# A change to a kernel

A Trainium2 kernel in Tile for eight cores. Each change is traced through the code before it is run; then its result is given, and at the end why.

## The inputs

From the reference program:

~~~python
kernel_name = 'mk_recurrent_d1_jaxref_r8_d90832'
~~~

The reference program's inputs, by name, type and shape, before any split over the cores:

~~~text
L0_attn_hidden_states: bfloat16 [8, 512, 128]
L0_attn_Wq: bfloat16 [128, 128]
L0_attn_bq: bfloat16 [128]
L0_attn_Wk: bfloat16 [128, 128]
L0_attn_bk: bfloat16 [128]
L0_attn_Wv: bfloat16 [128, 128]
L0_attn_bv: bfloat16 [128]
L0_attn_Wo: bfloat16 [384, 128]
L0_attn_bo: bfloat16 [128]
L0_attn_Wg: bfloat16 [128, 3]
L0_attn_bg: bfloat16 [3]
L0_attn_Wc: bfloat16 [512, 128]
L0_attn_bc: bfloat16 [128]
L0_attn_Ws: bfloat16 [128, 1]
L0_attn_bs: bfloat16 [1]
L0_ffn_Wq: bfloat16 [1024, 128]
L0_ffn_keys: bfloat16 [8, 32, 2, 64]
L0_ffn_W_down: bfloat16 [8192, 128]
L0_ffn_W_up: bfloat16 [8192, 128]
~~~

## The kernel

This version passes the check below. Lines that stand in the diff are not repeated here, as marked.

~~~python
import numpy as np
# ... lines 2 to 8 stand in the diff
    logical_to_physical_core_id,
)
F = mybir.dt.float32
B = mybir.dt.bfloat16
H = mybir.dt.float16
A = mybir.AluOpType
AF = mybir.ActivationFunctionType
X = mybir.AxisListType.X
SCALE = float(1.0 / np.sqrt(8.0))
# ... lines 18 to 23 stand in the diff
    rows = [(2, 2), (2, 3), (2, 4), None, None, None, (4, 2), (3, 2), (3, 3)]
    rows += [(0, j) for j in range(16)]
    rows += [(i, 0) for i in range(1, 16)] + [None]
    rows += [(1, j) for j in range(1, 8)] + [None] * 3 + [(i, 1) for i in range(7, 1, -1)]
    assert len(rows) == NE
    return rows
def constants():
    tri = (np.arange(128)[:, None] < np.arange(128)[None, :]).astype(np.float16)
    iota = np.broadcast_to(np.arange(1, 65, dtype=np.float16), (128, 64))
    sel = np.zeros((256, NE), np.float16)
    for e, ij in enumerate(candidates()):
        if ij is not None:
            sel[ij[0] * 16 + ij[1], e] = 1.0
    sel = sel.reshape(2, 128, NE).transpose(1, 0, 2).reshape(128, 2 * NE)
    return np.concatenate([tri, iota, sel], axis=1)
def window_mask():
    w = np.arange(4)[:, None]
    q = np.arange(128)[None, :]
    k = np.arange(80)[None, :]
    ind = (q // 32 == w).astype(np.float32)
    msk = np.where((k >= 16 * w) & (k < 16 * w + 32), 0.0, -1.0e30).astype(np.float32)
    return np.concatenate([ind, msk], axis=1)
def kernel(tc, ins, outs):
    nc = tc.nc
    out = outs[0]
    x = ins["L0_attn_hidden_states"]
    g = lambda n: ins["L0_attn_" + n]
    wdn, wup, wqf, keys = (ins["L0_ffn_" + n] for n in ("W_down", "W_up", "Wq", "keys"))
    ctab = constants()
    NCST = ctab.shape[1]
    cst = nc.inline_tensor(ctab, name="cst")
# ... lines 55 to 61 stand in the diff
        def T(name, shape, dt):
# ... lines 63 to 68 stand in the diff
            out=xs[:].rearrange("p (a b) d -> p a (b d)", a=2),
            in_=x[0].rearrange("(a p b) d -> p a (b d)", a=2, b=2),
        )
        keyn = T("keyn", [128, 2, 128], B)
        nc.sync.dma_start(
            out=keyn[:], in_=keys[:, :, :, :].rearrange("(a h) k p d -> (h k) a (p d)", a=2)
        )
        wqr = T("wqr", [64, 8, 2, 128], B)
        wq_v = wqf[:, :].rearrange("(p h e s) k -> p e h (s k)", p=2, h=8, s=2)
        for p in range(2):
            nc.sync.dma_start(
                out=wqr[32 * p : 32 * p + 32].rearrange("e h s k -> e h (s k)"), in_=wq_v[p]
            )
        cs = T("cs", [128, NCST], H)
        nc.sync.dma_start(out=cs[:], in_=cst[:, :])
        wa = T("wa", [128, 3, 128], B)
        for i, n in enumerate(("Wq", "Wk", "Wv")):
            nc.sync.dma_start(out=wa[:, i, :], in_=g(n)[:, :])
        wdr = T("wdr", [128, 2, 128], B)
        nc.sync.dma_start(out=wdr[:], in_=wdn[0:256, :].rearrange("(c r) d -> r c d", c=2))
        wur = T("wur", [128, 2, 128], B)
        nc.sync.dma_start(out=wur[:], in_=wup[0:256, :].rearrange("(c r) d -> r c d", c=2))
        wo = T("wo", [128, 3, 128], B)
        nc.sync.dma_start(out=wo[:], in_=g("Wo")[:, :].rearrange("(c d) k -> d c k", c=3))
        wc = T("wc", [128, 4, 128], B)
        nc.sync.dma_start(out=wc[:], in_=g("Wc")[:, :].rearrange("(c d) k -> d c k", c=4))
# ... lines 95 to 118 stand in the diff
        mv = T("mv", [128, 4, 2], F)
        lv = T("lv", [128, 4], F)
# ... lines 121 to 136 stand in the diff
            for b in range(2):
                mm(xt_ps[:, b, :], xnh[:, 2 * a + b, :], idh, start=True, stop=True)
# ... lines 139 to 184 stand in the diff
                mm(
                    s_ps[:].rearrange("q k p h -> q (k p h)"),
                    xtile(c),
                    mh[:].rearrange("q k p h -> q (k p h)"),
# ... lines 189 to 198 stand in the diff
        nc.gpsimd.memset(ws2[:, 1:2], 1.0)
        wmb = T("wmb", [4, 208], B)
# ... lines 201 to 214 stand in the diff
        sc_ps = bank("sc_ps", [128, 512])
        for c in range(4):
            mm(
                sc_ps[:, 128 * c : 128 * c + 128],
                ncol[:, c : c + 1].to_broadcast([128, 128]),
                idf[:],
                start=True,
                stop=True,
            )
        lg = T("lg", [128, 4], F)
# ... lines 225 to 243 stand in the diff
            ioh.unsqueeze(1).to_broadcast([128, 4, 64]),
# ... lines 245 to 346 stand in the diff
        wt = T("wt", [128, 3, 128], B)
        nc.scalar.copy(wt[:], wt_ps[:])
        av_ps = bank("av_ps", [128, 512])
        wo_f = wo[:].rearrange("d c k -> d (c k)")
        mm(av_ps[:, 0:128], wt[:, 0, :], wt[:, 1, :], start=True, stop=True)
        mm(av_ps[:, 128:512], wt[:, 2, :], wo_f, start=True, stop=True)
        av = T("av", [128, 512], H)
        nc.scalar.copy(av[:], av_ps[:])
        qa = av[:, 0:128]
        vo_w = lambda i: av[:, 128 + 128 * i : 256 + 128 * i]
        cb_ps = bank("cb_ps", [128, 512])
        mm(cb_ps[:, 384:385], wt[:, 1, :], bcol[:, 0:1], start=True, stop=True)
        mm(cb_ps[0:1, 0:384], bcol[:, 2:3], wo_f, start=True, stop=True)
        cq = T("cq", [128, 1], F)
        nc.scalar.copy(cq[:], cb_ps[:, 384:385])
        bvo = T("bvo", [1, 384], H)
        nc.scalar.copy(bvo[:], cb_ps[0:1, 0:384])
        g_ps = bank("g_ps", [128, 4, 3])
        for c in range(4):
            mm(g_ps[:, c, :], ones[0:1, :], brow[:, 128:131], start=True, stop=False)
            mm(g_ps[:, c, :], xth[:, 128 * c : 128 * c + 128], wg[:], start=False, stop=True)
# ... lines 368 to 375 stand in the diff
        sm = T("sm", [128, 12], F)
        nc.gpsimd.memset(sm[:], 1.0)
        nc.gpsimd.tensor_scalar(sm[:, 5:9], gsum[:], 1e-6, None, A.add)
        q_ps = bank("q_ps", [128, 512])
        mm(q_ps[:, 0:272], qa, xth[:, 0:272], start=True, stop=True)
        qw = T("qw", [128, 16, 32], H)
        act(qw[:, :, 0:16], q_ps[:, 0:256].rearrange("d (w i) -> d w i", i=16), AF.Identity, bias=cq[:])
        act(qw[:, :, 16:32], q_ps[:, 16:272].rearrange("d (w i) -> d w i", i=16), AF.Identity, bias=cq[:])
        xc_ps = bank("xc_ps", [128, 512])
        for r in range(4):
            mm(
                xc_ps[:, 0:128],
                wc[:, r, :],
                xth[:].rearrange("d (n r) -> d r n", r=4)[:, r, :],
                start=(r == 0),
                stop=(r == 3),
            )
        xc = T("xc", [128, 128], H)
        act(xc[:], xc_ps[:, 0:128], AF.Identity, bias=bcf[:])
# ... lines 395 to 429 stand in the diff
        mm(vc_ps[:], ones[0:1, :], bvo[:, 0:128], start=True, stop=False)
# ... lines 431 to 441 stand in the diff
        ptt(fac[:, 4:5], rc[:, 4:5], gn[:, 0:1], A.mult)
        for i, (lo, n) in enumerate(cuts):
            act(pg[:, lo : lo + n], pr[:, lo : lo + n], AF.Identity, scale=fac[:, i : i + 1])
        pt_ps = bank("pt_ps", [128, 640], H)
        for i in range(4):
            nc.tensor.transpose(pt_ps[0:80, 128 * i : 128 * i + 128], pg[:, 80 * i : 80 * i + 80], idh)
        nc.tensor.transpose(pt_ps[:, 512:640], pg[:, 320:448], idh)
        pt = T("pt", [128, 704], H)
        nc.scalar.copy(pt[0:80, 0:512], pt_ps[0:80, 0:512])
        nc.scalar.copy(pt[:, 512:640], pt_ps[:, 512:640])
        xq_ps = bank("xq_ps", [128, 512])
        for c in range(4):
            mm(xq_ps[:, 0:64], xnh[:, c, :], sel[:, c, :], start=(c == 0), stop=(c == 3))
        xq = T("xq", [128, 64], H)
        nc.scalar.copy(xq[:], xq_ps[:, 0:64])
        mm(xq_ps[:, 64:128], qa, xq[:], start=True, stop=True)
        qs = T("qs", [128, 64], H)
        act(qs[:], xq_ps[:, 64:128], AF.Identity, bias=cq[:])
        mm(xq_ps[0:64, 128:192], qs[:], xq[:], start=True, stop=True)
        mm(xq_ps[0:64, 256:384], ones[0:1, 0:64], bvo[:, 128:256], start=True, stop=False)
# ... lines 462 to 474 stand in the diff
        nc.tensor.transpose(ps2[:], pg[0:64, 448:512], idh[0:64, 0:64])
        nc.scalar.copy(pt[0:64, 640:704], ps2[:])
        y_t = [bank(f"y_ps{a}", [128, 2, 128]) for a in range(2)]
        even = lambda lo, n, rows: pt[0:rows, lo : lo + n].rearrange("k (p b) -> k b p", b=2)
        for c in (2, 3, 0, 1):
            a, b = c // 2, c % 2
            o = y_t[a][:, b, :]
            if b == 0:
                bo2 = brow[:, 0:128].unsqueeze(1).to_broadcast([1, 2, 128])
                mm(y_t[a][:], ones[0:1, :], bo2, start=True, stop=False, **kw)
            mm(o, xtile(c), idh, start=False, stop=False, **kw)
            for s in range(2):
                gi = 2 * a + s
                mm(
                    y_t[a][64 * s : 64 * s + 64, b, :], even(128 * gi, 128, 80)[:, b, :], vw[:, gi, :],
                    start=False, stop=(s == 1 and c == 3), **kw,
                )
            if a == 0:
                mm(y_t[a][0:64, b, :], even(512, 128, 128)[:, b, :], vc[:], start=False, stop=False, **kw)
        for b in range(2):
            mm(y_t[0][0:32, b, :], even(640, 64, 64)[:, b, :], vs[:], start=False, stop=(b == 1), **kw)
        s1 = T("s1", [128, 4], F)
        s2 = T("s2", [128, 4], F)
        rs2 = T("rs2", [128, 4], F)
        nb2 = T("nb2", [128, 4], F)
        var2 = T("var2", [128, 4], F)
        sh = T("sh", [128, 4, 128], H)
        pts = nc.gpsimd.tensor_scalar
        for a in (1, 0):
            sl = slice(2 * a, 2 * a + 2)
            for c in (2 * a, 2 * a + 1):
                y = y_t[a][:, c % 2, :]
                act(junk[:, 0:128], y, AF.Identity, accum_out=s1[:, c : c + 1])
                act(junk[:, 128:256], y, AF.Square, accum_out=s2[:, c : c + 1])
            pts(s1[:, sl], s1[:, sl], -1.0 / 128, None, A.mult)
            pts(s2[:, sl], s2[:, sl], 1.0 / 128, 4e-6, A.mult, A.add)
            ptt(var2[:, sl], s1[:, sl], s1[:, sl], A.mult)
            ptt(var2[:, sl], s2[:, sl], var2[:, sl], A.subtract)
            ptt(rs2[:, sl], var2[:, sl], half[:, sl], A.pow)
            ptt(nb2[:, sl], s1[:, sl], rs2[:, sl], A.mult)
            for c in (2 * a, 2 * a + 1):
                act(
# ... lines 517 to 542 stand in the diff
            vtt(at[:], wt_acc[:], gv[:, b : b + n, :], A.mult)
            f_ps = bank(f"f_ps{k}", [128, n, 128])
            for cc in range(n):
# ... lines 546 to 551 stand in the diff
            vtt(res[:], v[:], xs[:, sl, :], A.add)
            return res
        def send(cc, k, c0, n, res):
            sem = cc.sems[k]
            a, b = c0 // 2, c0 % 2
            ov = out[:, 256 * a : 256 * a + 256, :].rearrange("r (p b) d -> p r b d", b=2)[:, :, b : b + n, :]
            for arm in tc.SwitchCoreId([mybir.EngineType.Pool, mybir.EngineType.SP], n=128):
                rank = arm.logical % 8
                first = arm.logical - rank
                phys = [
                    logical_to_physical_core_id(first + r, arm.node_id_4, trn_type="TRN2") for r in range(8)
                ]
                pa = PhysicalAddress.from_phys(phys[0], node_id=arm.node_id_4)
                cc.remote_dma(
                    every[k][:, rank, :, :],
                    res[:],
                    remote_sem=sem,
                    dma_engine_mask=get_dma_mask_from_physical(int(arm) % 128, phys[0]),
                    pid=pa.pnc,
                    routing_id=pa.rid,
                )
                if rank == 0:
                    total = sum(bin(get_dma_mask_from_physical(p, phys[0])).count("1") for p in phys)
                    cc.wait_inc(sem, total, acquire=[every[k][:]])
                    nc.sync.dma_start(
                        out=ov.rearrange("p r b d -> p r (b d)") if n == 2 else ov[:, :, 0, :],
                        in_=every[k][:].rearrange("p r b d -> p r (b d)"),
                    )
# ... lines 580 to 600 stand in the diff
~~~

## The check

Each version is built for the chip and then run in the instruction-level simulator with its race detector on. The run must end, and the outputs must be finite and agree with the reference within bounds. A version can fail by a data race, a semaphore race, a deadlock, NaN or inf, wrong values, a read of memory that it has not written, or a refusal by the build. The simulator fills memory that was never written with NaN and refuses most reads of bytes that still belong to an earlier tile. Tile gives a tile its slot at its first write; tiles of one tag take their slots in the order in which the code first writes them, while other ready work may be reordered; a deadlock over slots is found when the kernel is built. The race detector takes semaphore waits and drains, with what follows from them, as order. Queue order serves between TensorE's matmuls and transposes, except in the row-tile case below; on another engine it does not order a compute instruction's write after an earlier compute instruction's read, whatever the distance. It also counts as data races, when nothing orders them, two engines on one PSUM bank and 32-partition quadrant, reads included; two matmuls from different row tiles of one tiling mode into one bank and quadrant; and two Pool instructions in which different Q7 cores both read or both write the same 16 partitions, the cores being counted from each operand's start partition. A wait on an engine's compute instruction covers its earlier compute instructions. Most reads of SBUF or PSUM bytes last written under another tensor's name are refused, padding included.

## Change 1, to the kernel above

~~~diff
--- before.py
+++ after.py
@@ -2,7 +2,6 @@
 import concourse.bass as bass
 import concourse.tile as tile
 from concourse import mybir
-from concourse.masks import make_identity
 from concourse.libnrt import (
     PhysicalAddress,
     get_dma_mask_from_physical,
@@ -18,6 +17,7 @@
 PAD = -60000.0
 NE = 57
 E0, A0, B0, V0, U0, NR = 32, 41, 57, 73, 89, 105
+FILL = [4, 14, 2, 2, 4, 10, 8, 10, 4, 1, 12]
 def input_shard_spec():
     return {"L0_attn_hidden_states": (("core_a", "core_b", "hbm"), None, None)}
 def candidates():
@@ -55,7 +55,11 @@
     wmk = nc.inline_tensor(window_mask(), name="wmk")
     mm = nc.tensor.matmul
     act = nc.scalar.activation
-    vtt = nc.vector.tensor_tensor
+    class Pinned:
+        def __getattr__(self, name):
+            return lambda *a, **k: tc.keep_in_program_order(getattr(nc.vector, name)(*a, **k))
+    V = Pinned()
+    vtt = V.tensor_tensor
     with tc.tile_pool(name="sb", bufs=1) as sb, tc.tile_pool(
         name="ps", bufs=8, space=bass.MemoryType.PSUM
     ) as psp:
@@ -63,6 +67,7 @@
             return sb.tile(shape, dt, name=name)
         def bank(name, shape, dt=F):
             return psp.tile(shape, dt, name=name, tag="bank")
+        kw = dict(skip_group_check=True)
         nc.scalar.preload_act_table_set("natural_log_exp_and_others")
         xs = T("xs", [128, 4, 128], B)
         nc.sync.dma_start(
@@ -95,24 +100,32 @@
         wm = T("wm", [4, 208], F)
         nc.sync.dma_start(out=wm[:], in_=wmk[:, :])
         epsc = T("epsc", [128, 1], F)
-        nc.vector.memset(epsc[:], 1e-5)
+        V.memset(epsc[:], 1e-5)
         ones = T("ones", [128, 128], H)
-        nc.vector.memset(ones[:], 1.0)
+        V.memset(ones[:], 1.0)
         idt = T("idt", [128, 128], H)
-        make_identity(nc, idt[:])
+        V.memset(idt[:], 0.0)
+        pin = tc.keep_in_program_order
+        one = nc.gpsimd.to_reg(1.0)
+        pin(
+            nc.gpsimd.affine_select(
+                out=idt[:], in_=idt[:], compare_op=A.not_equal, fill=one, base=0,
+                pattern=[[-1, 128]], channel_multiplier=1,
+            )
+        )
         idh = idt[:]
         half = T("half", [128, 4], F)
-        nc.vector.memset(half[:], -0.5)
+        V.memset(half[:], -0.5)
         ws2 = T("ws2", [128, 2], B)
-        nc.gpsimd.dma_start(out=ws2[:, 0:1], in_=g("Ws")[:, :])
+        pin(nc.gpsimd.dma_start(out=ws2[:, 0:1], in_=g("Ws")[:, :]))
         bcol = T("bcol", [128, 3], B)
         for i, n in enumerate(("bq", "bc", "bv")):
-            nc.gpsimd.dma_start(out=bcol[:, i : i + 1], in_=g(n)[:].rearrange("(d o) -> d o", o=1))
+            pin(nc.gpsimd.dma_start(out=bcol[:, i : i + 1], in_=g(n)[:].rearrange("(d o) -> d o", o=1)))
         wg = T("wg", [128, 3], B)
-        nc.gpsimd.dma_start(out=wg[:], in_=g("Wg")[:, :])
+        pin(nc.gpsimd.dma_start(out=wg[:], in_=g("Wg")[:, :]))
         brow = T("brow", [1, 132], B)
-        nc.gpsimd.dma_start(out=brow[:, 128:131], in_=g("bg")[:].rearrange("(o d) -> o d", o=1))
-        nc.gpsimd.dma_start(out=brow[:, 0:128], in_=g("bo")[:].rearrange("(o d) -> o d", o=1))
+        pin(nc.gpsimd.dma_start(out=brow[:, 128:131], in_=g("bg")[:].rearrange("(o d) -> o d", o=1)))
+        pin(nc.gpsimd.dma_start(out=brow[:, 0:128], in_=g("bo")[:].rearrange("(o d) -> o d", o=1)))
         trih, ioh = cs[:, 0:128], cs[:, 128:192]
         selm = lambda c: cs[:, 192 + NE * c : 192 + NE * (c + 1)]
         st = T("st", [128, 4, 6], F)
@@ -121,16 +134,25 @@
         rstd = T("rstd", [128, 4], F)
         xnh = T("xnh", [128, 4, 128], H)
         xth = T("xth", [128, 512], H)
-        def ln_half(a):
+        kt = T("kt", [64, 2, 256], B)
+        mh = T("mh", [128, 32, 2, 8], H)
+        xab = [tuple(T(f"x{n}{hf}", [128, 32, 2, 2, 8], H) for n in "ab") for hf in range(2)]
+        S_t = [T(f"S{hf}", [128, NR, 16], H) for hf in range(2)]
+        def xtile(c):
+            a, b = c // 2, c % 2
+            return xth[:, 256 * a : 256 * a + 256].rearrange("d (p b) -> d b p", b=2)[:, b, :]
+        def ln_stats(a):
             for c in (2 * a, 2 * a + 1):
-                nc.vector.bn_stats(st[:, c, :], xs[:, c, :])
+                V.bn_stats(st[:, c, :], xs[:, c, :])
+        def ln_aggr(a):
             for c in (2 * a, 2 * a + 1):
-                nc.vector.bn_aggr(mv[:, c, :], st[:, c, :])
+                V.bn_aggr(mv[:, c, :], st[:, c, :])
             s2 = slice(2 * a, 2 * a + 2)
             act(lv[:, s2], mv[:, s2, 1], AF.Ln, bias=epsc[:])
             act(rstd[:, s2], lv[:, s2], AF.Exp, scale=-0.5)
+        def ln_apply(a):
             for c in (2 * a, 2 * a + 1):
-                nc.vector.tensor_scalar(
+                V.tensor_scalar(
                     xnh[:, c, :], xs[:, c, :], mv[:, c, 0:1], rstd[:, c : c + 1], A.subtract, A.mult
                 )
             xt_ps = bank(f"xt_ps{a}", [128, 2, 128])
@@ -139,46 +161,29 @@
             nc.scalar.copy(
                 xth[:, 256 * a : 256 * a + 256].rearrange("d (p b) -> d b p", b=2), xt_ps[:]
             )
-        def xtile(c):
-            a, b = c // 2, c % 2
-            return xth[:, 256 * a : 256 * a + 256].rearrange("d (p b) -> d b p", b=2)[:, b, :]
-        xr_ps = bank("xr_ps", [128, 4, 128])
-        for c in range(4):
-            mm(xr_ps[:, c, :], xs[:, c, :], idh, start=True, stop=True)
-        xrt = T("xrt", [128, 4, 128], B)
-        nc.scalar.copy(xrt[:], xr_ps[:])
-        kt_ps = bank("kt_ps", [64, 2, 256])
-        for a in range(2):
-            kv = keyn[:, a, :].rearrange("q (e s) -> q s e", s=2)
-            for s in range(2):
-                mm(kt_ps[:, s, 128 * a : 128 * a + 128], kv[:, s, :], idh, start=True, stop=True)
-        kt = T("kt", [64, 2, 256], B)
-        nc.scalar.copy(kt[:], kt_ps[:])
-        mh = T("mh", [128, 32, 2, 8], H)
-        for p in range(2):
-            m_ps = bank(f"m_ps{p}", [128, 8, 32])
-            for h in range(8):
+        def fold_keys():
+            kt_ps = bank("kt_ps", [64, 2, 256])
+            for a in range(2):
+                kv = keyn[:, a, :].rearrange("q (e s) -> q s e", s=2)
                 for s in range(2):
-                    mm(
-                        m_ps[:, h, :],
-                        wqr[32 * p : 32 * p + 32, h, s, :],
-                        kt[32 * p : 32 * p + 32, s, 32 * h : 32 * h + 32],
-                        start=(s == 0),
-                        stop=(s == 1),
-                    )
-            eng = (nc.scalar.copy, nc.vector.tensor_copy)[p]
-            eng(mh[:, :, p, :].rearrange("q k h -> q h k"), m_ps[:])
-        ln_half(0)
-        xab = []
-        S_t = []
-        for hf in range(2):
-            xa = T(f"xa{hf}", [128, 32, 2, 2, 8], H)
-            xb = T(f"xb{hf}", [128, 32, 2, 2, 8], H)
-            xab.append((xa, xb))
-            S = T(f"S{hf}", [128, NR, 16], H)
-            S_t.append(S)
+                    mm(kt_ps[:, s, 128 * a : 128 * a + 128], kv[:, s, :], idh, start=True, stop=True)
+            nc.scalar.copy(kt[:, 0, :], kt_ps[:, 0, :])
+            V.tensor_copy(kt[:, 1, :], kt_ps[:, 1, :])
+        def fold_queries():
+            for p in range(2):
+                m_ps = bank(f"m_ps{p}", [128, 8, 32])
+                for h in range(8):
+                    for s in range(2):
+                        mm(
+                            m_ps[:, h, :],
+                            wqr[32 * p : 32 * p + 32, h, s, :],
+                            kt[32 * p : 32 * p + 32, s, 32 * h : 32 * h + 32],
+                            start=(s == 0),
+                            stop=(s == 1),
+                        )
+                eng = (nc.scalar.copy, V.tensor_copy)[p]
+                eng(mh[:, :, p, :].rearrange("q k h -> q h k"), m_ps[:])
         def sims_half(hf):
-            xa, xb = xab[hf]
             for cc in (1, 0):
                 c = 2 * hf + cc
                 s_ps = bank(f"s_ps{c}", [128, 32, 2, 8])
@@ -189,10 +194,22 @@
                     start=True,
                     stop=True,
                 )
-                evac = nc.vector.tensor_copy if (hf, cc) == (0, 1) else nc.scalar.copy
-                evac(xa[:, :, :, cc, :], s_ps[:])
+                evac = V.tensor_copy if (hf, cc) == (0, 1) else nc.scalar.copy
+                evac(xab[hf][0][:, :, :, cc, :], s_ps[:])
+        ln_stats(0)
+        ln_aggr(0)
+        ln_stats(1)
+        fold_keys()
+        ln_apply(0)
+        ln_aggr(1)
+        fold_queries()
+        ln_apply(1)
         sims_half(0)
-        ln_half(1)
+        xr_ps = bank("xr_ps", [128, 4, 128])
+        for c in range(4):
+            mm(xr_ps[:, c, :], xs[:, c, :], idh, start=True, stop=True)
+        xrt = T("xrt", [128, 4, 128], B)
+        nc.scalar.copy(xrt[:], xr_ps[:])
         sims_half(1)
         idf = T("idf", [128, 128], F)
         nc.gpsimd.tensor_copy(idf[:], idh)
@@ -201,14 +218,160 @@
         nc.gpsimd.tensor_copy(wmb[:], wm[:])
         bcf = T("bcf", [128, 1], F)
         nc.gpsimd.tensor_copy(bcf[:], bcol[:, 1:2])
-        kw = dict(skip_group_check=True)
+        wdu_ps = bank("wdu_ps", [128, 256])
+        for c in range(2):
+            mm(wdu_ps[:, 0:NE], wdr[:, c, :], selm(c), start=(c == 0), stop=(c == 1))
+        for c in range(2):
+            mm(wdu_ps[0:NE, 128:256], selm(c), wur[:, c, :], start=(c == 0), stop=(c == 1))
+        wdt = T("wdt", [128, NE], B)
+        nc.scalar.copy(wdt[:], wdu_ps[:, 0:NE])
+        wu = T("wu", [NE, 128], B)
+        nc.scalar.copy(wu[:], wdu_ps[0:NE, 128:256])
+        ht_ps = bank("ht_ps", [NE, 512])
+        mm(ht_ps[:], wdt[:], xth[:], start=True, stop=True)
+        gt = T("gt", [NE, 512], F)
+        act(gt[:], ht_ps[:], AF.Gelu)
+        for S in S_t:
+            for lo, n in ((35, 3), (72, 1), (80, 3)):
+                nc.gpsimd.memset(S[:, lo : lo + n, :], PAD)
+        def clean(src, dst, n):
+            v = src.rearrange("q (b n) l -> q b n l", n=n)
+            w = dst.rearrange("q (b n) l -> q b n l", n=n)
+            m = n // 2
+            return [
+                lambda: vtt(w[:, :, 0:m, :], v[:, :, 0:m, :], v[:, :, m:n, :], A.max),
+                lambda: vtt(w[:, :, m:n, :], v[:, :, 0:m, :], v[:, :, m:n, :], A.min),
+            ]
+        def odd_even(src, dst, p, k):
+            v = src.rearrange("q (b n) l -> q b n l", n=2 * p)
+            w = dst.rearrange("q (b n) l -> q b n l", n=2 * p)
+            j = 0 if k == p else k
+            def pairs(t, which):
+                t = t[:, :, j : 2 * p - j, :].rearrange("q b (g z) l -> q b g z l", z=2 * k)
+                return t[:, :, :, k * which : k * which + k, :].rearrange("q b g i l -> q b g (i l)")
+            def first():
+                if j:
+                    ends = lambda t: t.rearrange("q b (m j) l -> q b m (j l)", j=j)[:, :, :: 2 * p // j - 1, :]
+                    nc.gpsimd.tensor_copy(ends(w), ends(v))
+                vtt(pairs(w, 0), pairs(v, 0), pairs(v, 1), A.max)
+            return [first, lambda: vtt(pairs(w, 1), pairs(v, 0), pairs(v, 1), A.min)]
+        def sort_steps(hf):
+            cur, nxt = (t[:].rearrange("q k p c h -> q k (p c h)") for t in xab[hf])
+            steps = []
+            for p in (1, 2, 4, 8):
+                k = p
+                while k >= 1:
+                    steps.append(odd_even(cur, nxt, p, k))
+                    cur, nxt = nxt, cur
+                    k //= 2
+            def merge(dst, src):
+                return [lambda: vtt(dst[:, 0:16], src[:, 0:16], src[:, 16:32][:, ::-1, :], A.max)]
+            steps.append(merge(nxt, cur))
+            cur, nxt = nxt, cur
+            for n in (16, 8, 4, 2):
+                steps.append(clean(cur[:, 0:16], nxt[:, 0:16], n))
+                cur, nxt = nxt, cur
+            return steps, cur[:, 0:16]
+        def cand_steps(hf, srt, tt):
+            S = S_t[hf]
+            sx, sy = srt[:, :, 0:16], srt[:, :, 16:32]
+            def bc(ap, n):
+                return ap.to_broadcast([128, n, 16])
+            zy = lambda j, n=1: S[:, A0 + j : A0 + j + n]
+            zx = lambda i, n=1: S[:, B0 - 1 + i : B0 - 1 + i + n]
+            return [
+                lambda: tt(S[:, A0 : A0 + 16], sy, bc(sy[:, 0:1], 16), A.subtract),
+                lambda: tt(S[:, B0 : B0 + 15], sx[:, 1:16], bc(sx[:, 0:1], 15), A.subtract),
+                lambda: tt(S[:, V0 : V0 + 7], zy(1, 7), bc(zx(1), 7), A.add),
+                lambda: tt(S[:, V0 + 10 : V0 + 16], zx(2, 6)[:, ::-1], bc(zy(1), 6), A.add),
+                lambda: tt(S[:, E0 : E0 + 3], zy(2, 3), bc(zx(2), 3), A.add),
+                lambda: tt(S[:, E0 + 6 : E0 + 8], zx(3, 2)[:, ::-1], bc(zy(2), 2), A.add),
+                lambda: tt(S[:, E0 + 8 : E0 + 9], zx(3), zy(3), A.add),
+            ]
+        def threshold_steps(hf):
+            S = S_t[hf]
+            ex = T(f"ex{hf}", [128, NE, 16], H)
+            W1 = T(f"W1{hf}", [128, 40, 16], H)
+            W2 = T(f"W2{hf}", [128, 40, 16], H)
+            K = T(f"K{hf}", [128, 48, 16], H)
+            def first():
+                act(ex[:], S[:, E0 : E0 + NE], AF.Exp)
+                nc.gpsimd.tensor_copy(K[:, 37:38], S[:, E0 + 8 : E0 + 9])
+                vtt(S[:, U0 : U0 + 16], S[:, A0 : A0 + 16], S[:, B0 : B0 + 16][:, ::-1], A.max)
+            steps = [
+                [first],
+                clean(S[:, V0 : V0 + 32], S[:, 0:32], 16),
+                clean(S[:, 0:40], W1[:], 8),
+                clean(W1[:], W2[:], 4),
+                clean(W2[:], W1[:], 2),
+                [lambda: vtt(K[:, 0:16], W1[:, 0:16], W1[:, 16:32][:, ::-1], A.max)],
+                [lambda: vtt(K[:, 16:24], K[:, 0:8], K[:, 8:16], A.min)],
+                clean(K[:, 16:24], K[:, 24:32], 8),
+                clean(K[:, 24:32], K[:, 16:24], 4),
+                clean(K[:, 16:24], K[:, 24:32], 2),
+                [lambda: vtt(K[:, 32:37], K[:, 26:31], W1[:, 32:37][:, ::-1], A.min)],
+                [lambda: vtt(K[:, 38:42], K[:, 31:35], K[:, 34:38], A.max)],
+                [lambda: vtt(K[:, 42:44], K[:, 38:40], K[:, 40:42], A.max)],
+                [lambda: vtt(K[:, 44:45], K[:, 42:43], K[:, 43:44], A.max)],
+            ]
+            mk = T(f"mk{hf}", [128, NE, 16], H)
+            w = T(f"w{hf}", [128, NE, 16], H)
+            wn = T(f"wn{hf}", [128, NE, 16], H)
+            den = T(f"den{hf}", [128, 16], F)
+            rd = T(f"rd{hf}", [128, 1, 16], H)
+            def mask():
+                vtt(mk[:], S[:, E0 : E0 + NE], K[:, 44:45].to_broadcast([128, NE, 16]), A.is_ge)
+            def weigh():
+                vtt(w[:], ex[:], mk[:], A.mult)
+            def total():
+                V.tensor_reduce(den[:], w[:].rearrange("q e l -> q l e"), axis=X, op=A.add)
+            def invert():
+                with nc.allow_low_precision("softmax weights are held in fp16"):
+                    V.reciprocal(rd[:, 0, :], den[:])
+            steps += [[mask], [weigh], [total], [invert]]
+            return steps, wn, lambda l0, n: vtt(
+                wn[:, :, l0 : l0 + n], w[:, :, l0 : l0 + n], rd[:, :, l0 : l0 + n].to_broadcast([128, NE, n]),
+                A.mult,
+            )
+        def flat(steps):
+            return [f for step in steps for f in step]
+        def weave(main, other, every):
+            res, other = [], list(other)
+            for step in main:
+                res += step
+                for _ in range(every):
+                    if other:
+                        res.append(other.pop(0))
+            return res, other
+        sort0, srt0 = sort_steps(0)
+        sort1, srt1 = sort_steps(1)
+        ptt = nc.gpsimd.tensor_tensor
+        thr0, wn0, norm0 = threshold_steps(0)
+        thr1, wn1, norm1 = threshold_steps(1)
+        LAG = 3
+        queue = flat(sort0[:LAG])
+        q, rest = weave(sort0[LAG:], flat(sort1), 2)
+        queue += q
+        queue += [lambda: [f() for f in cand_steps(0, srt0, ptt)]]
+        queue += rest[:-2]
+        q, rest = weave(thr0[:-1], rest[-2:] + cand_steps(1, srt1, vtt) + flat(thr1[:-4]), 2)
+        queue += q + rest
+        queue.reverse()
+        def fill_past(f):
+            while f in queue:
+                fill(1)
+        def fill(n):
+            for _ in range(n):
+                if queue:
+                    queue.pop()()
         u_ps = bank("u_ps", [128, 8])
         for c in range(4):
             mm(u_ps[:, c : c + 1], xrt[:, c, :], ws2[:, 0:1], start=True, stop=True)
         mm(u_ps[:, 4:5], ones[:], ws2[:, 0:1], start=True, stop=True)
+        fill(FILL[0])
         ncol = T("ncol", [128, 6], F)
-        nc.vector.tensor_copy(ncol[:, 4:5], u_ps[:, 4:5])
-        nc.vector.scalar_tensor_tensor(
+        V.tensor_copy(ncol[:, 4:5], u_ps[:, 4:5])
+        V.scalar_tensor_tensor(
             ncol[:, 0:4], mv[:, :, 0], ncol[:, 4:5], u_ps[:, 0:4], A.mult, A.subtract
         )
         vtt(ncol[:, 0:4], ncol[:, 0:4], rstd[:], A.mult)
@@ -225,19 +388,22 @@
         junk = T("junk", [128, 512], H)
         for c in range(4):
             act(junk[:], sc_ps[:], AF.Sign, bias=ncol[:, c : c + 1], scale=-1.0, accum_out=lg[:, c : c + 1])
+        fill(FILL[1])
         mt = T("mt", [128, 2, 2], H)
-        nc.vector.tensor_scalar(mt[:].rearrange("p a b -> p (a b)"), lg[:], -384.0, None, A.is_le)
+        V.tensor_scalar(mt[:].rearrange("p a b -> p (a b)"), lg[:], -384.0, None, A.is_le)
         pos_ps = bank("pos_ps", [128, 2, 2])
         mm(pos_ps[:], trih, mt[:, :, 0:1].to_broadcast([128, 2, 2]), start=True, stop=False, **kw)
         mm(pos_ps[:], trih, mt[:, :, 1:2].to_broadcast([128, 2, 2]), start=False, stop=False, **kw)
         for b in range(2):
             mm(pos_ps[:, 1, :], ones[:], mt[:, 0, b : b + 1].to_broadcast([128, 2]), start=False, stop=False, **kw)
         mm(pos_ps[:, :, 1], idh, mt[:, :, 0], start=False, stop=True, **kw)
+        fill(FILL[2])
         pos = T("pos", [128, 4], H)
-        nc.vector.scalar_tensor_tensor(
+        V.scalar_tensor_tensor(
             pos[:], pos_ps[:].rearrange("p a b -> p (a b)"), 1.0, mt[:].rearrange("p a b -> p (a b)"),
             A.add, A.mult,
         )
+        fill(FILL[3])
         sel = T("sel", [128, 4, 64], H)
         vtt(
             sel[:],
@@ -245,102 +411,6 @@
             pos[:].unsqueeze(2).to_broadcast([128, 4, 64]),
             A.is_equal,
         )
-        for S in S_t:
-            for lo, n in ((35, 3), (72, 1), (80, 3)):
-                nc.gpsimd.memset(S[:, lo : lo + n, :], PAD)
-        def mirror(src, dst, n):
-            v = src.rearrange("q (b n) l -> q b n l", n=n)
-            w = dst.rearrange("q (b n) l -> q b n l", n=n)
-            m = n // 2
-            a0, a1 = v[:, :, 0:m, :], v[:, :, m:n, :][:, :, ::-1, :]
-            vtt(w[:, :, 0:m, :], a0, a1, A.max)
-            vtt(w[:, :, m:n, :][:, :, ::-1, :], a0, a1, A.min)
-        def clean(src, dst, n):
-            v = src.rearrange("q (b n) l -> q b n l", n=n)
-            w = dst.rearrange("q (b n) l -> q b n l", n=n)
-            m = n // 2
-            vtt(w[:, :, 0:m, :], v[:, :, 0:m, :], v[:, :, m:n, :], A.max)
-            vtt(w[:, :, m:n, :], v[:, :, 0:m, :], v[:, :, m:n, :], A.min)
-        def sort_half(hf):
-            cur, nxt = (t[:].rearrange("q k p c h -> q k (p c h)") for t in xab[hf])
-            for n in (2, 4, 8, 16):
-                mirror(cur, nxt, n)
-                cur, nxt = nxt, cur
-                k = n // 2
-                while k > 1:
-                    clean(cur, nxt, k)
-                    cur, nxt = nxt, cur
-                    k //= 2
-            vtt(nxt[:, 0:16], cur[:, 0:16], cur[:, 16:32][:, ::-1, :], A.max)
-            cur, nxt = nxt, cur
-            for n in (16, 8, 4, 2):
-                clean(cur[:, 0:16], nxt[:, 0:16], n)
-                cur, nxt = nxt, cur
-            return cur[:, 0:16]
-        def cand_half(hf, srt, eng):
-            S = S_t[hf]
-            tt = eng.tensor_tensor
-            sx, sy = srt[:, :, 0:16], srt[:, :, 16:32]
-            def bc(ap, n):
-                return ap.to_broadcast([128, n, 16])
-            zy = lambda j, n=1: S[:, A0 + j : A0 + j + n]
-            zx = lambda i, n=1: S[:, B0 - 1 + i : B0 - 1 + i + n]
-            tt(S[:, A0 : A0 + 16], sy, bc(sy[:, 0:1], 16), A.subtract)
-            tt(S[:, B0 : B0 + 15], sx[:, 1:16], bc(sx[:, 0:1], 15), A.subtract)
-            tt(S[:, V0 : V0 + 7], zy(1, 7), bc(zx(1), 7), A.add)
-            tt(S[:, V0 + 10 : V0 + 16], zx(2, 6)[:, ::-1], bc(zy(1), 6), A.add)
-            tt(S[:, E0 : E0 + 3], zy(2, 3), bc(zx(2), 3), A.add)
-            tt(S[:, E0 + 6 : E0 + 8], zx(3, 2)[:, ::-1], bc(zy(2), 2), A.add)
-            tt(S[:, E0 + 8 : E0 + 9], zx(3), zy(3), A.add)
-        def threshold_half(hf):
-            S = S_t[hf]
-            ex = T(f"ex{hf}", [128, NE, 16], H)
-            act(ex[:], S[:, E0 : E0 + NE], AF.Exp)
-            W1 = T(f"W1{hf}", [128, 40, 16], H)
-            W2 = T(f"W2{hf}", [128, 40, 16], H)
-            K = T(f"K{hf}", [128, 48, 16], H)
-            vtt(S[:, U0 : U0 + 16], S[:, A0 : A0 + 16], S[:, B0 : B0 + 16][:, ::-1], A.max)
-            clean(S[:, V0 : V0 + 32], S[:, 0:32], 16)
-            clean(S[:, 0:40], W1[:], 8)
-            clean(W1[:], W2[:], 4)
-            clean(W2[:], W1[:], 2)
-            vtt(K[:, 0:16], W1[:, 0:16], W1[:, 16:32][:, ::-1], A.max)
-            vtt(K[:, 16:24], K[:, 0:8], K[:, 8:16], A.min)
-            clean(K[:, 16:24], K[:, 24:32], 8)
-            clean(K[:, 24:32], K[:, 16:24], 4)
-            clean(K[:, 16:24], K[:, 24:32], 2)
-            nc.gpsimd.tensor_copy(K[:, 37:38], S[:, E0 + 8 : E0 + 9])
-            vtt(K[:, 32:37], K[:, 26:31], W1[:, 32:37][:, ::-1], A.min)
-            vtt(K[:, 38:42], K[:, 31:35], K[:, 34:38], A.max)
-            vtt(K[:, 42:44], K[:, 38:40], K[:, 40:42], A.max)
-            vtt(K[:, 44:45], K[:, 42:43], K[:, 43:44], A.max)
-            mk = T(f"mk{hf}", [128, NE, 16], H)
-            w = T(f"w{hf}", [128, NE, 16], H)
-            wn = T(f"wn{hf}", [128, NE, 16], H)
-            den = T(f"den{hf}", [128, 16], F)
-            rd = T(f"rd{hf}", [128, 1, 16], H)
-            return dict(S=S, ex=ex, thr=K[:, 44:45], mk=mk, w=w, wn=wn, den=den, rd=rd)
-        def mask_weights(q, l0, n):
-            sl = slice(l0, l0 + n)
-            vtt(
-                q["mk"][:, :, sl],
-                q["S"][:, E0 : E0 + NE, sl],
-                q["thr"][:, :, sl].to_broadcast([128, NE, n]),
-                A.is_ge,
-            )
-            vtt(q["w"][:, :, sl], q["ex"][:, :, sl], q["mk"][:, :, sl], A.mult)
-        def norm_weights(q, l0, n):
-            sl = slice(l0, l0 + n)
-            with nc.allow_low_precision("softmax weights are held in fp16"):
-                nc.vector.reciprocal(q["rd"][:, 0, sl], q["den"][:, sl])
-            vtt(q["wn"][:, :, sl], q["w"][:, :, sl], q["rd"][:, :, sl].to_broadcast([128, NE, n]), A.mult)
-        def den_dve(q, l0, n):
-            nc.vector.tensor_reduce(
-                q["den"][:, l0 : l0 + n],
-                q["w"][:, :, l0 : l0 + n].rearrange("q e l -> q l e"),
-                axis=X,
-                op=A.add,
-            )
         wt_ps = bank("wt_ps", [128, 3, 128])
         for i in range(3):
             mm(wt_ps[:, i, :], wa[:, i, :], idh, start=True, stop=True)
@@ -368,8 +438,9 @@
         eg = T("eg", [128, 4, 3], F)
         act(eg[:], g_ps[:], AF.Exp, scale=-1.0)
         nc.gpsimd.tensor_scalar(eg[:], eg[:], 1.0, None, A.add)
+        fill(FILL[4])
         gs = T("gs", [128, 4, 3], F)
-        nc.vector.reciprocal(gs[:], eg[:])
+        V.reciprocal(gs[:], eg[:])
         gsum = T("gsum", [128, 4], F)
         nc.gpsimd.tensor_tensor(gsum[:], gs[:, :, 0], gs[:, :, 1], A.add)
         nc.gpsimd.tensor_tensor(gsum[:], gsum[:], gs[:, :, 2], A.add)
@@ -395,35 +466,42 @@
         mm(xc_ps[:, 128:256], qa, xc[:], start=True, stop=True)
         qc = T("qc", [128, 128], H)
         act(qc[:], xc_ps[:, 128:256], AF.Identity, bias=cq[:])
-        a_ps = bank("a_ps", [128, 512])
+        a_ps = bank("a_ps", [128, 320])
+        mm(
+            a_ps[:].rearrange("q (g k) -> q g k", g=4), wmb[:, 0:128],
+            wmb[:, 128:208].unsqueeze(1).to_broadcast([4, 4, 80]), start=True, stop=False, **kw,
+        )
         for i in range(4):
-            o = a_ps[:, 80 * i : 80 * i + 80]
-            mm(o, wmb[:, 0:128], wmb[:, 128:208], start=True, stop=False)
             mm(
-                o,
+                a_ps[:, 80 * i : 80 * i + 80],
                 qw[:, 4 * i : 4 * i + 4, :].rearrange("d w i -> d (w i)"),
                 xth[:, 64 * i : 64 * i + 80],
                 start=False,
-                stop=True,
-            )
-        mm(a_ps[:, 320:448], qc[:], xc[:], start=True, stop=True)
+                stop=(i == 3),
+                **kw,
+            )
+        mm(xc_ps[:, 256:384], qc[:], xc[:], start=True, stop=True)
         mx = T("mx", [128, 6], F)
         nmx = T("nmx", [128, 6], F)
         pr = T("pr", [128, 512], H)
         pg = T("pg", [128, 512], H)
-        nc.vector.reduce_max(mx[:, 0:4], a_ps[:, 0:320].rearrange("q (g k) -> q g k", g=4), axis=X)
-        nc.vector.reduce_max(mx[:, 4:5], a_ps[:, 320:448], axis=X)
+        fill(FILL[5])
+        V.reduce_max(mx[:, 0:4], a_ps[:, 0:320].rearrange("q (g k) -> q g k", g=4), axis=X)
+        V.reduce_max(mx[:, 4:5], xc_ps[:, 256:384], axis=X)
         nc.gpsimd.tensor_scalar(nmx[:, 0:5], mx[:, 0:5], -SCALE, None, A.mult)
         cuts = [(80 * i, 80) for i in range(4)] + [(320, 128)]
         for i, (lo, n) in enumerate(cuts):
             act(
-                pr[:, lo : lo + n], a_ps[:, lo : lo + n], AF.Exp,
+                pr[:, lo : lo + n], a_ps[:, lo : lo + n] if i < 4 else xc_ps[:, 256:384], AF.Exp,
                 bias=nmx[:, i : i + 1], scale=SCALE, accum_out=sm[:, i : i + 1],
             )
         vw_ps = bank("vw_ps", [80, 4, 128])
+        mm(
+            vw_ps[:], ones[0:1, 0:80], bvo[:, 256:384].unsqueeze(1).to_broadcast([1, 4, 128]),
+            start=True, stop=False, **kw,
+        )
         for i in range(4):
-            mm(vw_ps[:, i, :], ones[0:1, 0:80], bvo[:, 256:384], start=True, stop=False)
-            mm(vw_ps[:, i, :], xth[:, 64 * i : 64 * i + 80], vo_w(2), start=False, stop=True)
+            mm(vw_ps[:, i, :], xth[:, 64 * i : 64 * i + 80], vo_w(2), start=False, stop=(i == 3), **kw)
         vw = T("vw", [80, 4, 128], H)
         nc.scalar.copy(vw[:], vw_ps[:])
         vc_ps = bank("vc_ps", [128, 128])
@@ -431,11 +509,11 @@
         mm(vc_ps[:], xc[:], vo_w(0), start=False, stop=True)
         vc = T("vc", [128, 128], H)
         nc.scalar.copy(vc[:], vc_ps[:])
+        fill(FILL[6])
         rc = T("rc", [128, 10], F)
-        nc.vector.reciprocal(rc[:, 0:9], sm[:, 0:9])
+        V.reciprocal(rc[:, 0:9], sm[:, 0:9])
         fac = T("fac", [128, 6], F)
         gn = T("gn", [128, 2], F)
-        ptt = nc.gpsimd.tensor_tensor
         ptt(fac[:, 0:4], rc[:, 0:4], rc[:, 5:9], A.mult)
         ptt(fac[:, 0:4], fac[:, 0:4], gs[:, :, 2], A.mult)
         ptt(gn[:], gs[:, 0, 0:2], rc[:, 5:6].to_broadcast([128, 2]), A.mult)
@@ -462,13 +540,15 @@
         mm(xq_ps[0:64, 256:384], xq[:], vo_w(1), start=False, stop=True)
         vs = T("vs", [64, 128], H)
         nc.scalar.copy(vs[:], xq_ps[0:64, 256:384])
-        nc.vector.reduce_max(mx[0:64, 5:6], xq_ps[0:64, 128:192], axis=X)
+        fill(FILL[7])
+        V.reduce_max(mx[0:64, 5:6], xq_ps[0:64, 128:192], axis=X)
         nc.gpsimd.tensor_scalar(nmx[0:64, 5:6], mx[0:64, 5:6], -SCALE, None, A.mult)
         act(
             pr[0:64, 448:512], xq_ps[0:64, 128:192], AF.Exp,
             bias=nmx[0:64, 5:6], scale=SCALE, accum_out=sm[0:64, 9:10],
         )
-        nc.vector.reciprocal(rc[0:64, 9:10], sm[0:64, 9:10])
+        fill(FILL[8])
+        V.reciprocal(rc[0:64, 9:10], sm[0:64, 9:10])
         ptt(fac[0:64, 5:6], rc[0:64, 9:10], gn[0:64, 1:2], A.mult)
         act(pg[0:64, 448:512], pr[0:64, 448:512], AF.Identity, scale=fac[0:64, 5:6])
         ps2 = bank("ps2", [64, 64], H)
@@ -517,26 +597,15 @@
                     sh[:, c, :], y_t[a][:, c % 2, :], AF.Identity,
                     bias=nb2[:, c : c + 1], scale=rs2[:, c : c + 1],
                 )
-        wdu_ps = bank("wdu_ps", [128, 256])
-        for c in range(2):
-            mm(wdu_ps[:, 0:NE], wdr[:, c, :], selm(c), start=(c == 0), stop=(c == 1))
-        for c in range(2):
-            mm(wdu_ps[0:NE, 128:256], selm(c), wur[:, c, :], start=(c == 0), stop=(c == 1))
-        wdt = T("wdt", [128, NE], B)
-        nc.scalar.copy(wdt[:], wdu_ps[:, 0:NE])
-        wu = T("wu", [NE, 128], B)
-        nc.scalar.copy(wu[:], wdu_ps[0:NE, 128:256])
-        srt0 = sort_half(0)
-        cand_half(0, srt0, nc.gpsimd)
-        srt1 = sort_half(1)
         every = [T(f"every{k}", [128, 8, n, 128], B) for k, n in enumerate((2, 1, 1))]
-        def final(k, c0, n, q):
+        def gather(k, c0, n, wn):
             l0 = 8 * (c0 % 2)
-            res = T(f"res{k}", [128, n, 128], B)
             wt_acc = bank(f"wt_acc{k}", [NE, n, 128])
             for cc in range(n):
                 for h in range(8):
-                    mm(wt_acc[:, cc, :], q["wn"][:, :, l0 + 8 * cc + h], idh, start=(h == 0), stop=(h == 7))
+                    mm(wt_acc[:, cc, :], wn[:, :, l0 + 8 * cc + h], idh, start=(h == 0), stop=(h == 7))
+            return wt_acc
+        def expert(k, c0, n, wt_acc):
             at = T(f"at{k}", [NE, n, 128], H)
             a, b = c0 // 2, c0 % 2
             gv = gt[:, 256 * a : 256 * a + 256].rearrange("e (p b) -> e b p", b=2)
@@ -546,6 +615,9 @@
                 mm(f_ps[:, cc, :], at[:, cc, :], wu[:], start=True, stop=True)
             u = T(f"u{k}", [128, n, 128], H)
             act(u[:], f_ps[:], AF.Silu)
+            return u
+        def result(k, c0, n, u):
+            res = T(f"res{k}", [128, n, 128], B)
             sl = slice(c0, c0 + n)
             v = T(f"v{k}", [128, n, 128], H)
             vtt(v[:], u[:], sh[:, sl, :], A.mult)
@@ -580,21 +652,29 @@
         with tc.collective(
             replica_groups=[list(range(8))], shared_outs=[e[:] for e in every], sems=3
         ) as cc:
-            q0 = threshold_half(0)
-            mask_weights(q0, 0, 16)
-            cand_half(1, srt1, nc.vector)
-            q1 = threshold_half(1)
-            ht_ps = bank("ht_ps", [NE, 512])
-            mm(ht_ps[:], wdt[:], xth[:], start=True, stop=True)
-            gt = T("gt", [NE, 512], F)
-            act(gt[:], ht_ps[:], AF.Gelu)
-            den_dve(q0, 0, 16)
-            norm_weights(q0, 0, 16)
-            res = final(0, 0, 2, q0)
-            send(cc, 0, 0, 2, res)
-            for k in range(2):
-                mask_weights(q1, 8 * k, 8)
-                den_dve(q1, 8 * k, 8)
-                norm_weights(q1, 8 * k, 8)
-                res = final(1 + k, 2 + k, 1, q1)
-                send(cc, 1 + k, 2 + k, 1, res)
+            fill_past(thr0[-2][0])
+            fill(FILL[9])
+            thr0[-1][0]()
+            fill(1)
+            norm0(0, 16)
+            wt0 = gather(0, 0, 2, wn0)
+            fill(FILL[10])
+            u0 = expert(0, 0, 2, wt0)
+            fill(len(queue))
+            tail = flat(thr1[-4:])
+            tail[0]()
+            tail[1]()
+            tail[2]()
+            res0 = result(0, 0, 2, u0)
+            tail[3]()
+            send(cc, 0, 0, 2, res0)
+            norm1(0, 8)
+            wt1 = gather(1, 2, 1, wn1)
+            norm1(8, 8)
+            wt2 = gather(2, 3, 1, wn1)
+            u1 = expert(1, 2, 1, wt1)
+            u2 = expert(2, 3, 1, wt2)
+            res1 = result(1, 2, 1, u1)
+            send(cc, 1, 2, 1, res1)
+            res2 = result(2, 3, 1, u2)
+            send(cc, 2, 3, 1, res2)
~~~

### Trace

1. The hunks, in order.
- The `make_identity` import goes and `FILL` (11 counts) comes in.
- `Pinned`/`V` wraps `nc.vector` calls in `tc.keep_in_program_order`, and `kw` moves up.
- Identity: `V.memset` plus a pinned `affine_select`. The Pool loads are pinned.
- `kt`, `mh`, `xab`, `S_t` are created early. `ln_half` splits in three. `kt_ps` is evacuated by two engines. `xr_ps` moves after `sims_half(0)`.
- `wdu_ps`, `ht_ps`, `gt` and the PAD memsets move up.
- The sort becomes odd-even merge steps held in a closure `queue`. Candidate and threshold work become steps too, and `fill` calls are strewn through the attention part.
- `a_ps` shrinks to 320 columns with one mask matmul. The compressed scores move to `xc_ps[:, 256:384]`. `vw_ps` gets one bias matmul.
- `final` splits into `gather`, `expert`, `result`, and the collective body is rewritten.

2. Identity. `V.memset(idt[:], 0.0)` writes all of `idt`. The select then tests p - i with `not_equal`: off the diagonal the 0 stays, on it `fill=one` gives 1.0. Both operands are SBUF, legal on Pool. `to_reg(1.0)` is made on the same engine before its use. How the builder encodes a float there is not printed. Tile orders memset before select through `idt`.

3. `kt_ps`: `nc.scalar.copy(kt[:, 0, :], kt_ps[:, 0, :])` and `V.tensor_copy(kt[:, 1, :], kt_ps[:, 1, :])`. `[64, 2, 256]` fp32 is 2048 bytes, one bank, so two engines read the same bank and quadrants. The Trainium skill's PSUM page counts even a ScalarE read against a VectorE read as a collision. Does anything keep them apart? Tile's bank tracker serializes any same-bank pair of two engines within a tensor, and both reads are of `kt_ps`. Not a race. `fold_queries` then reads both halves of `kt`, both written.

4. Prologue data. `ln_apply(0)` needs `mv`, `rstd` columns 0:2, written by `ln_aggr(0)`; `ln_apply(1)` follows `ln_aggr(1)`. `sims_half(0)` reads `mh`, filled for p = 0 and 1, and `xth` of half 0. `ht_ps` reads all of `xth`, written by both `ln_apply` calls, and `wdt`, copied just above. `ncol` reads `mv`, `rstd`, `u_ps`, all written earlier.

5. Odd-even network, p = 1: k = 1, j = 0, blocks of 2, one group; every row of `nxt` is written. For p = 4, k = 2: j = 2, rows 2:6 form one group of 4, pairs (2,4), (3,5). `ends` has m = 4, step 8 // 2 - 1 = 3, thus units 0 and 3, rows 0:2 and 6:8. All 8 rows are covered. For p = 8, k = 1: rows 1:15, seven groups, m = 16, step 15, rows 0 and 15 copied. Max goes to the lower row, so blocks of 16 come out descending, which is Batcher's merge. Operands have three free dims at most (b, g, i·l), as many as the reversed `mirror` of the old code had. Ten steps return `cur` to xa, `merge` writes xb, and four cleans end in xb.
The Pool copies and the Vector pairs touch separate rows, and Tile tracks the write-after-read when buffers swap two steps later. Every Pool operand starts at partition 0, so each core keeps its own partitions.

6. Closures. Do late-bound loop names break them? `odd_even` and `clean` bind `v`, `w`, `j`, `m`, `k` per call, and `merge(nxt, cur)` takes its arguments at once. `den`, `rd`, `w`, `wn` are locals of each `threshold_steps` call. Nothing rebinds.

7. Queue order by count. One sort has 10·2 + 1 + 4·2 = 29 closures. The first 3 steps give 6. The weave over 12 steps adds 23 closures of sort0 and pops 24 of sort1, leaving `rest` = 5. Next comes the single closure for the seven `cand_steps(0, ...)`, by which time sort0 is complete. `rest[:-2]` adds 3.
Then `thr0[:-1]` is 17 steps (24 closures) and the others are 2 + 7 + 21 = 30. Two per step use up 30 after 15 steps, so `rest` is empty. sort1's last clean precedes `cand_steps(1)`, which precedes `thr1`. Total 6 + 47 + 1 + 3 + 54 = 111. `queue.reverse()` with `pop()` gives back this order.

8. Draining. `FILL[0]` to `FILL[8]` sum to 58+4 on a careless count; re-added: 4+14+2+2+4+10+8+10+4 = 58. So 53 remain at the collective. `fill_past(thr0[-2][0])` runs until `total` of half 0 is gone; that is the last closure, so everything is emitted. Later `fill` calls meet `if queue:` and do nothing. Then `thr0[-1][0]()` inverts `den0`, and `norm0(0, 16)` writes all of `wn0` before `gather`. For half 1, `tail[0..3]` are mask, weigh, total, invert, all ahead of `norm1`. `gather(1, 2, 1, wn1)` reads columns 0:8 after `norm1(0, 8)`, and `gather(2, 3, 1, wn1)` reads 8:16 after `norm1(8, 8)`.

9. Threshold buffers. `S` 35:38, 72, 80:83 get PAD before any fill. The candidate steps cover 32:35, 38:41, 41:57, 57:72, 73:80, 83:89, so the Exp over rows 32:89 reads written bytes. `K[:, 37:38]` is now copied early; nothing writes row 37 again (`K[:, 32:37]` stops at 36) before `K[:, 34:38]` is read. `rd` in fp16 is written inside `allow_low_precision`, entered when the closure runs.

10. `a_ps`: one matmul with `start=True` writes 4·80 = 320 columns on 128 partitions and sets their bits; the four score matmuls with `start=False` add. In the old code each start came per slice; here no second start clears the bank. `vw_ps`: 512 columns, 2048 bytes, one bank, 80 partitions; `bvo` is written before. Operands are fp16 with fp16, or bf16 with bf16. K = 4 or 1 followed by K = 128 or 80 is not two row tiles of one mode, and TensorE queue order holds.

11. `xc_ps[:, 256:384]` with `start=True` clears bits in a bank whose two earlier groups are finished and already consumed: `qc` depends on the second. `reduce_max` and the Exp then read 256:384, written. Is 320:448 of `pr` still matched? `cuts[4]` is (320, 128), and 256:384 is 128 wide.

12. Slots. Tag `bank` has 8. First writes run kt, xt0, m0, m1, xt1, s1, s0, xr, then s3 on kt's slot, read out before. `xc_ps` now lives longer: after it come a, vw, vc, pt, xq, ps2, y1, y0, and its slot passes on only after the Exp read. At the end wt_acc0, f0, wt_acc1, wt_acc2, f1, f2 all follow consumed tiles. Pinning Vector to program order adds edges that all point forward, as slot order does; no cycle forms.

13. Sends. `res0` is sent on sem 0, `res1` on 1, `res2` on 2, each once per core, with the same totals and same `every[k]`. Pinned Vector work after the first send needs nothing from the receivers.

14. Weighing: no step ended in a fault. The riskiest new access is the pair of reads of `kt_ps` by two engines, closed by Tile's serialization of `nc.scalar.copy(kt[:, 0, :], ...)` and `V.tensor_copy(kt[:, 1, :], ...)` on one tensor's bank. The residue is builder behaviour of `to_reg` and the pins, which is not printed. The forecast is a pass.

Verdict before the run: it passes the check (chance of passing: 84 in 100).

### Result

The version passed the check.

## Why change 1 passed

A near version read memory that it had not written, or went out of bounds:

~~~text
concourse.bass_interp.WorkerFailure: Worker process crashed during simulation: 1 (exit code 1), 2 (exit code 1), 3 (exit code 1), 4 (exit code 1), 5 (exit code 1), 6 (exit code 1), 7 (exit code 1), 8 (exit code 1)
Worker 1 raised RuntimeError: Attempt to read data for sbuf tensor den0_279 (id: 52) accessed memory that's uninitialized
(The other workers' errors are in this exception's `raised`, and on stderr.)
~~~

From that version to this one:

~~~diff
--- before.py
+++ after.py
@@ -18,5 +18,5 @@
 NE = 57
 E0, A0, B0, V0, U0, NR = 32, 41, 57, 73, 89, 105
-FILL = [4, 14, 2, 2, 4, 10, 8, 10, 4, 20, 12]
+FILL = [4, 14, 2, 2, 4, 10, 8, 10, 4, 1, 12]
 def input_shard_spec():
     return {"L0_attn_hidden_states": (("core_a", "core_b", "hbm"), None, None)}
@@ -358,4 +358,7 @@
         queue += q + rest
         queue.reverse()
+        def fill_past(f):
+            while f in queue:
+                fill(1)
         def fill(n):
             for _ in range(n):
@@ -650,4 +653,5 @@
             replica_groups=[list(range(8))], shared_outs=[e[:] for e in every], sems=3
         ) as cc:
+            fill_past(thr0[-2][0])
             fill(FILL[9])
             thr0[-1][0]()
~~~

The weak point is the split of the queue work from `thr0[-1][0]()`, which is `invert` and reads `den0` through `V.reciprocal(rd[:, 0, :], den[:])`. Its only writer is `total`, queued as the last closure: the queue has 6 + 47 + 1 + 3 + 54 = 111 closures, and `total` is the last of the 24 of `thr0[:-1]`, after the 30 woven in.

The fills before the collective take 4+14+2+2+4+10+8+10+4 = 58, so 53 are left. The near version called `fill(FILL[9])` with 20, leaving 33, `total` among them. `invert` was then emitted first, and the message reports just this: `den0_279` read while uninitialized.

`fill_past(thr0[-2][0])` removes the dependence on the count: `while f in queue` runs until `total` has been emitted, and, since it is last, the queue is empty. `norm0` then also reads a written `rd` and `w`. The later fills do nothing; FILL[9] = 1 alone would have left 52 closures.

The deciding rule is from the code and the message: program order of the emitted instructions defines the dependency, so a read emitted before its writer finds unwritten bytes. Tile orders what is emitted; it cannot supply a missing earlier write.

The trace in hindsight. The forecast was right. Step 8 decided it: it counted 58 and 53 and showed that `fill_past` emits `total` before `invert`; the near version's message bears this out. Step 7's 111 holds.

Two steps are false in detail. Step 5: "when buffers swap two steps later"; `cur, nxt = nxt, cur` follows every step, so the buffer just read is rewritten in the next step. Step 10: "followed by K = 128 or 80"; the `a_ps` and `vw_ps` product matmuls contract over 128, and 80 is the number of output rows of `vw_ps`.

Step 14 ranked the `kt_ps` pair riskiest, although the place that broke nearby was the `den0` order. Step 2 rested on the unprinted encoding of `to_reg`, step 12 on each slot coming free for a later tile. The pass settles the slot doubt, since a deadlock over slots is found when the kernel is built, and the `to_reg` doubt for the simulator only; the chip was not run.

To carry over. When work is moved into a queue emitted by counts, count the closures up to the writer of every value that code outside the queue reads, and check that a line such as `fill_past` forces that writer out first.
